# A change to a kernel

A Trainium2 kernel in Tile for eight cores. Each change is traced through the code before it is run; then its result is given, and at the end why.

## The inputs

From the reference program:

~~~python
kernel_name = 'mk_adj_resnorm_d2_adj_256_c4acf1'
~~~

The reference program's inputs, by name, type and shape, before any split over the cores:

~~~text
x: bfloat16 [128, 128, 256]
adj: bfloat16 [128, 128, 128]
L0_gnn_w_se: bfloat16 [3, 256]
L0_gnn_b_se: bfloat16 [3]
L0_gnn_conv1_w: bfloat16 [256, 256, 1]
L0_gnn_bn1_g: bfloat16 [256]
L0_gnn_bn1_b: bfloat16 [256]
L0_gnn_bn1_m: bfloat16 [256]
L0_gnn_bn1_v: bfloat16 [256]
L0_gnn_conv2_w: bfloat16 [256, 256, 17]
L0_gnn_bn2_g: bfloat16 [256]
L0_gnn_bn2_b: bfloat16 [256]
L0_gnn_bn2_m: bfloat16 [256]
L0_gnn_bn2_v: bfloat16 [256]
L0_gnn_w_msg: bfloat16 [256, 256]
L0_gnn_b_msg: bfloat16 [256]
L0_gnn_w_ih: bfloat16 [768, 512]
L0_gnn_b_ih: bfloat16 [768]
L0_gnn_w_hh: bfloat16 [768, 256]
L0_gnn_b_hh: bfloat16 [768]
L1_gnn_weight: bfloat16 [256, 256]
L1_gnn_bias: bfloat16 [256]
~~~

## The kernel

This version passes the check below.

~~~python
import concourse.bass as bass
import concourse.tile as tile
from concourse import mybir
BF = mybir.dt.bfloat16
F32 = mybir.dt.float32
AF = mybir.ActivationFunctionType
OP = mybir.AluOpType
EPS = 1e-5
LV = 2
Q = 1 << LV
MB = 128 // Q
PADM = 8 // Q
M = MB + 2 * PADM
NB = 16
GB = 4
NG = NB // GB
GROUPS = [(0, 4), (4, 4), (8, 4), (12, 2), (14, 2)]
TAPS = 17
def bitrev(v):
    r = 0
    for _ in range(LV):
        r = (r << 1) | (v & 1)
        v >>= 1
    return r
def input_shard_spec():
    a = ("core_a", "core_b", "hbm")
    return {"x": (a, None, None), "adj": (a, None, None)}
def fir_leaves(taps, phases, sub, depth):
    if depth == 0:
        return [(taps, phases[0])]
    a, b = taps[0::2], taps[1::2]
    s = [t | (b[i] if i < len(b) else frozenset()) for i, t in enumerate(a)]
    e, o = phases[0::2], phases[1::2]
    ze = e[1:] + [(e[0][0], e[0][1] + 1)]
    d0 = lambda: [sub(u, v) for u, v in zip(e, o)]
    d2 = lambda: [sub(u, v) for u, v in zip(ze, o)]
    return (fir_leaves(a, d0(), sub, depth - 1) + fir_leaves(s, o, sub, depth - 1)
            + fir_leaves(b, d2(), sub, depth - 1))
def kernel(tc, ins, outs):
    nc = tc.nc
    V, G, A, T = nc.vector, nc.gpsimd, nc.scalar, nc.tensor
    ins = {k: v[tuple(slice(None) for _ in v.shape)] for k, v in ins.items()}
    out = outs[0][:, :, :]
    x, adj = ins["x"], ins["adj"]
    groups = [list(range(8))]
    from contextlib import ExitStack
    with ExitStack() as es:
        cp = es.enter_context(tc.tile_pool(name="const", bufs=1))
        wk = es.enter_context(tc.tile_pool(name="work", bufs=2))
        w1 = es.enter_context(tc.tile_pool(name="work1", bufs=1))
        big = es.enter_context(tc.tile_pool(name="big", bufs=1))
        pcv = es.enter_context(tc.tile_pool(name="pcv", bufs=3, space=bass.MemoryType.PSUM))
        pm = es.enter_context(tc.tile_pool(name="pm", bufs=5, space=bass.MemoryType.PSUM))
        def bank(name):
            return pm.tile([128, 512], F32, name=name, tag="mm")
        def bankb(name):
            return pm.tile([128, 1024], BF, name=name, tag="mm")
        xs = [cp.tile([128, GB, 256], BF, name=f"xs{g}") for g in range(NG)]
        adjn = cp.tile([128, NB, 128], BF, name="adjn")
        w1n = cp.tile([128, 2, 256], BF, name="w1n")
        wmn = cp.tile([128, 2, 256], BF, name="wmn")
        w2n = big.tile([128, 2, 256 * TAPS], BF, name="w2n", offset=0)
        wihn = cp.tile([128, 6, 512], BF, name="wihn")
        whhn = cp.tile([128, 6, 256], BF, name="whhn")
        wL = cp.tile([128, 2, 256], BF, name="wL")
        wsen = cp.tile([3, 256], BF, name="wsen")
        rows = cp.tile([32, 128], BF, name="rows")
        bmsg = cp.tile([128, 256], BF, name="bmsg")
        bL = cp.tile([128, 256], BF, name="bL")
        bse = cp.tile([128, 3], BF, name="bse")
        S, C = nc.sync, nc.scalar
        ident = cp.tile([128, 128], BF, name="ident")
        V.memset(ident[:], 1.0)
        G.affine_select(out=ident[:], in_=ident[:], compare_op=OP.is_equal, fill=0.0, base=0,
                        pattern=[[-1, 128]], channel_multiplier=1)
        G.dma_start(out=wsen[:], in_=ins["L0_gnn_w_se"])
        r = 0
        rowof = {}
        for nm in ("bn1_g", "bn1_b", "bn1_m", "bn1_v", "bn2_g", "bn2_b", "bn2_m", "bn2_v", "b_ih", "b_hh"):
            t = ins["L0_gnn_" + nm]
            n = t.shape[0] // 128
            rowof[nm] = r
            C.dma_start(out=rows[r:r + n, :], in_=t.rearrange("(t p) -> t p", p=128))
            r += n
        nrow = r
        def ldx(g):
            S.dma_start(out=xs[g][:], in_=x[GB * g:GB * g + GB].rearrange("b n d -> n b d"))
        ldx(0)
        S.dma_start(out=w1n[:], in_=ins["L0_gnn_conv1_w"].rearrange("(t p) i k -> p t (i k)", p=128))
        ldx(1)
        ldx(2)
        ldx(3)
        w2src = ins["L0_gnn_conv2_w"].rearrange("(t p) i k -> p t (i k)", p=128)
        def ldw2(h):
            for t in range(2):
                sl = slice(h * 128 * TAPS, (h + 1) * 128 * TAPS)
                S.dma_start(out=w2n[:, t, sl], in_=w2src[:, t, sl])
        ldw2(0)
        S.dma_start(out=wmn[:], in_=ins["L0_gnn_w_msg"].rearrange("(t p) i -> p t i", p=128))
        ldw2(1)
        S.dma_start(out=bmsg[:], in_=ins["L0_gnn_b_msg"].unsqueeze(0).to_broadcast([128, 256]))
        S.dma_start(out=bse[:], in_=ins["L0_gnn_b_se"].unsqueeze(0).to_broadcast([128, 3]))
        S.dma_start(out=adjn[:], in_=adj.rearrange("b n m -> n b m"))
        S.dma_start(out=whhn[:], in_=ins["L0_gnn_w_hh"].rearrange("(t p) i -> p t i", p=128))
        S.dma_start(out=wihn[:], in_=ins["L0_gnn_w_ih"].rearrange("(t p) i -> p t i", p=128))
        S.dma_start(out=wL[:], in_=ins["L1_gnn_weight"].rearrange("(t p) o -> p t o", p=128))
        S.dma_start(out=bL[:], in_=ins["L1_gnn_bias"].unsqueeze(0).to_broadcast([128, 256]))
        perm = cp.tile([128, 128], BF, name="perm")
        V.tensor_copy(perm[:].rearrange("p (q m) -> p q m", m=MB)[:, 0], ident[:, 0::Q])
        for q in range(1, Q):
            V.tensor_copy(perm[:].rearrange("p (q m) -> p q m", m=MB)[:, q], ident[:, bitrev(q)::Q])
        invp = cp.tile([128, 128], BF, name="invp")
        pi_ = bankb("pinv")
        T.transpose(pi_[:, 0:128], perm[:], ident[:])
        V.tensor_copy(invp[:], pi_[:, 0:128])
        mhalf = cp.tile([128, 8], F32, name="mhalf")
        V.memset(mhalf[:], -0.5)
        hp = cp.tile([128, 2, Q, NB, M], BF, name="hp")
        for kt in range(2):
            v = hp[:, kt].rearrange("p q b m -> p (q b) m")
            V.memset(v[:, :, 0:PADM], 0.0)
            V.memset(v[:, :, PADM + MB:M], 0.0)
        vec = cp.tile([128, nrow], F32, name="vec")
        sc = {k: (cp.tile([128, 2], F32, name="scale" + k), cp.tile([128, 2], F32, name="bias" + k)) for k in "12"}
        brz = cp.tile([128, 4], F32, name="brz")
        def vc(nm, n=2, off=0):
            return vec[:, rowof[nm] + off:rowof[nm] + off + n]
        def stage_vec():
            pv = bankb("pv")
            T.transpose(pv[:, 0:nrow], rows[0:nrow, :], ident[0:nrow, 0:nrow])
            V.tensor_copy(vec[:], pv[:, 0:nrow])
            for k in ("1", "2"):
                s_, b_ = sc[k]
                V.tensor_scalar(s_[:], vc(f"bn{k}_v"), EPS, None, OP.add)
                G.tensor_tensor(s_[:], s_[:], mhalf[:, 0:2], OP.pow)
                V.tensor_tensor(s_[:], s_[:], vc(f"bn{k}_g"), OP.mult)
                V.tensor_tensor(b_[:], s_[:], vc(f"bn{k}_m"), OP.mult)
                V.tensor_tensor(b_[:], vc(f"bn{k}_b"), b_[:], OP.subtract)
            V.tensor_tensor(brz[:], vc("b_ih", 4), vc("b_hh", 4), OP.add)
            V.tensor_scalar(brz[:, 0:2], brz[:, 0:2], 0.5, None, OP.mult)
            V.tensor_scalar(brz[:, 2:4], brz[:, 2:4], -0.5, None, OP.mult)
        evac_ctr = [0]
        def evac(o, i):
            evac_ctr[0] += 1
            if evac_ctr[0] % 2:
                A.copy(o, i)
            else:
                V.tensor_copy(o, i)
        def wtrans(dst, nat, n_ot, n_kt):
            for kt in range(n_kt):
                for o0 in range(0, n_ot, 8):
                    n = min(8, n_ot - o0)
                    p = bankb("wt")
                    for j in range(n):
                        T.transpose(p[:, 128 * j:128 * j + 128], nat[:, o0 + j, 128 * kt:128 * kt + 128], ident[:])
                    evac(dst[:, kt, 128 * o0:128 * (o0 + n)], p[:, 0:128 * n])
        w1T = cp.tile([128, 2, 256], BF, name="w1T")
        wmT = cp.tile([128, 2, 256], BF, name="wmT")
        wseT = cp.tile([128, 2, 4], BF, name="wseT")
        wihT = cp.tile([128, 4, 768], BF, name="wihT")
        whhT = cp.tile([128, 2, 768], BF, name="whhT")
        def stage_wse():
            pse = bankb("pse")
            for kt in range(2):
                T.transpose(pse[:, 4 * kt:4 * kt + 3], wsen[:, 128 * kt:128 * kt + 128], ident[0:3, 0:3])
            V.tensor_copy(wseT[:, :, 0:3], pse[:, 0:8].rearrange("p (k c) -> p k c", c=4)[:, :, 0:3])
        xT = cp.tile([128, 2, NB * 128], BF, name="xT")
        xT2 = cp.tile([128, 2, NB * 128], BF, name="xT2")
        adjT = cp.tile([128, NB, 128], BF, name="adjT")
        nmpT = cp.tile([128, 2, NB * 128], BF, name="nmpT")
        tabL = cp.tile([128, NB, 32], BF, name="tabL")
        tabR = cp.tile([128, NB, 32], BF, name="tabR")
        RBs = [cp.tile([128, 512], BF, name=f"RB{i}") for i in range(2)]
        for t_ in RBs:
            G.memset(t_[:], 0.0)
        V.memset(tabL[:], 0.0)
        V.memset(tabR[:], 0.0)
        V.memset(tabL[:, :, 14:16], -1.0)
        V.memset(tabR[:, :, 12:14], 1.0)
        def stage_x(g):
            p = bankb("px")
            for kt in range(2):
                for b in range(GB):
                    T.transpose(p[:, 512 * kt + 128 * b:512 * kt + 128 * b + 128],
                                xs[g][:, b, 128 * kt:128 * kt + 128], perm[:])
            sl = slice(512 * g, 512 * g + 512)
            V.tensor_copy(xT[:, :, sl], p[:].rearrange("p (k c) -> p k c", k=2))
            G.tensor_scalar(xT2[:, :, sl], xT[:, :, sl], 2.0, 0.0, OP.mult, OP.add)
        def stage_c1(g):
            sl = slice(512 * g, 512 * g + 512)
            for ot in range(2):
                p = bank("pc1")
                for kt in range(2):
                    T.matmul(p[:], lhsT=w1T[:, kt, 128 * ot:128 * ot + 128], rhs=xT[:, kt, sl],
                             start=(kt == 0), stop=(kt == 1))
                A.activation(hp[:, ot, :, GB * g:GB * g + GB, PADM:PADM + MB].rearrange("p q b m -> p b q m"),
                             p[:].rearrange("p (b q m) -> p b q m", q=Q, b=GB), AF.Relu,
                             bias=sc["1"][1][:, ot:ot + 1], scale=sc["1"][0][:, ot:ot + 1])
        msgs = {}
        def stage_s():
            ps = bank("ps")
            for b in range(NB):
                for kt in range(2):
                    T.matmul(ps[:, 4 * b:4 * b + 3], lhsT=xT[:, kt, 128 * b:128 * b + 128], rhs=wseT[:, kt, 0:3],
                             start=(kt == 0), stop=(kt == 1))
            s = w1.tile([128, NB, 3], F32, name="s")
            s2 = w1.tile([128, NB, 3], F32, name="s2")
            sq = w1.tile([128, NB, 1], F32, name="sq")
            V.tensor_tensor(s[:], ps[:, 0:4 * NB].rearrange("p (b c) -> p b c", c=4)[:, :, 0:3],
                            bse[:].unsqueeze(1).to_broadcast([128, NB, 3]), OP.add)
            tl, tr = tabL[:], tabR[:]
            V.tensor_copy(tr[:, :, 0:3], s[:])
            V.tensor_tensor(tr[:, :, 6:9], s[:], tr[:, :, 0:3], OP.subtract)
            V.tensor_copy(tr[:, :, 3:6], tr[:, :, 0:3])
            V.tensor_copy(tr[:, :, 9:12], tr[:, :, 6:9])
            for c, o in ((0, 0), (3, 6), (6, 0), (9, 6)):
                V.tensor_scalar(tl[:, :, c:c + 3], tr[:, :, o:o + 3], 2.0, None, OP.mult)
            V.tensor_tensor(s2[:], s[:], s[:], OP.mult)
            V.tensor_tensor(sq[:], s2[:, :, 0:1], s2[:, :, 1:2], OP.add)
            V.tensor_tensor(sq[:], sq[:], s2[:, :, 2:3], OP.add)
            V.tensor_copy(tr[:, :, 14:15], sq[:])
            V.tensor_tensor(tr[:, :, 15:16], sq[:], tr[:, :, 14:15], OP.subtract)
            V.tensor_scalar(tl[:, :, 12:14], tr[:, :, 14:16], -1.0, None, OP.mult)
        def stage_msg(g):
            ap_ = wk.tile([128, GB, Q, MB], BF, name="ap_")
            for q in range(Q):
                G.tensor_copy(ap_[:, :, q], adjn[:, GB * g:GB * g + GB, bitrev(q)::Q])
            p = bankb("pa")
            for b in range(GB):
                T.transpose(p[:, 128 * b:128 * b + 128], ap_[:, b].rearrange("p q m -> p (q m)"), ident[:])
            A.copy(adjT[:, GB * g:GB * g + GB].rearrange("p b n -> p (b n)"), p[:, 0:512])
            tl, tr = tabL[:, GB * g:GB * g + GB], tabR[:, GB * g:GB * g + GB]
            pt = bankb("pt")
            T.transpose(pt[:, 0:128], tl.rearrange("p b c -> p (b c)"), ident[:])
            T.transpose(pt[:, 128:256], tr.rearrange("p b c -> p (b c)"), invp[:])
            LT = wk.tile([128, 128], BF, name="LT")
            V.tensor_copy(LT[:], pt[:, 0:128])
            RB = RBs[g % 2]
            for b in range(GB):
                A.copy(RB[32 * b:32 * b + 32, 128 * b:128 * b + 128], pt[32 * b:32 * b + 32, 128:256])
            pd = bank("pd")
            T.matmul(pd[:], lhsT=LT[:], rhs=RB[:], start=True, stop=True)
            ex = wk.tile([128, 512], BF, name="ex")
            A.activation(ex[:], pd[:], AF.Exp)
            at = wk.tile([128, GB, 128], BF, name="at")
            G.tensor_tensor(at[:].rearrange("p b n -> p (b n)"), ex[:],
                            adjT[:, GB * g:GB * g + GB].rearrange("p b n -> p (b n)"), OP.mult)
            msg = wk.tile([128, GB, 256], BF, name="msg")
            for h in range(GB // 2):
                p = bank("pm_")
                for b2 in range(2):
                    for kt in range(2):
                        T.matmul(p[:, 256 * b2:256 * b2 + 256], lhsT=xT[:, kt, 128 * (GB * g + 2 * h + b2):128 * (GB * g + 2 * h + b2 + 1)],
                                 rhs=wmT[:, kt], start=(kt == 0), stop=(kt == 1))
                V.tensor_tensor(msg[:, 2 * h:2 * h + 2], p[:].rearrange("p (b d) -> p b d", b=2),
                                bmsg[:].unsqueeze(1).to_broadcast([128, 2, 256]), OP.add)
            V.tensor_scalar(msg[:], msg[:], 0.0, None, OP.max)
            msgs[g] = (msg, at)
        def stage_nmp(g):
            msg, at = msgs[g]
            for dt in range(2):
                p = bank("pn")
                for b in range(GB):
                    T.matmul(p[:, 128 * b:128 * b + 128], lhsT=msg[:, b, 128 * dt:128 * dt + 128],
                             rhs=at[:, b].rearrange("p (m h j) -> p j h m", h=2, j=2), start=True, stop=True)
                A.copy(nmpT[:, dt, 512 * g:512 * g + 512], p[:])
        slots = {}
        def add_slot(s):
            slots[s] = len(slots)
        for k in range(TAPS):
            add_slot(frozenset([k]))
        for k in range(0, 16, 2):
            add_slot(frozenset([k, k + 1]))
        for k in range(0, 16, 4):
            add_slot(frozenset([k, k + 2]))
        for k in range(0, 16, 4):
            add_slot(frozenset([k + 1, k + 3]))
        for k in range(0, 16, 4):
            add_slot(frozenset([k, k + 1, k + 2, k + 3]))
        NS = len(slots)
        w2T = cp.tile([128, 2, NS, 256], BF, name="w2T")
        def stage_w2(kt):
            for k0 in range(0, TAPS, 4):
                n = min(4, TAPS - k0)
                p = bankb("w2")
                for k in range(n):
                    for ot in range(2):
                        nat = w2n[:, ot].rearrange("p (i k) -> p i k", k=TAPS)
                        T.transpose(p[:, 256 * k + 128 * ot:256 * k + 128 * ot + 128],
                                    nat[:, 128 * kt:128 * kt + 128, k0 + k], ident[:])
                evac(w2T[:, kt, k0:k0 + n].rearrange("p k o -> p (k o)"), p[:, 0:256 * n])
            W = w2T[:, kt]
            V.tensor_tensor(W[:, 17:25], W[:, 0:16:2], W[:, 1:16:2], OP.add)
            V.tensor_tensor(W[:, 25:29], W[:, 0:16:4], W[:, 2:16:4], OP.add)
            G.tensor_tensor(W[:, 29:33], W[:, 1:16:4], W[:, 3:16:4], OP.add)
            V.tensor_tensor(W[:, 33:37], W[:, 17:25:2], W[:, 18:25:2], OP.add)
        sig = []
        def stage_pre(b0, nb):
            cache = {}
            n = [0]
            def ap(view):
                t, sh = view
                return t, sh
            def sub(u, v):
                key = (u, v)
                if key in cache:
                    return cache[key]
                (ku, su), (kv, sv) = u, v
                lu, lv = lens[ku] - su, lens[kv] - sv
                ln = min(lu, lv)
                sig.append(wk.tile([128, 2, nb, M], BF, name=f"sig{n[0]}"))
                k = ("s", len(sig) - 1)
                lens[k] = ln
                n[0] += 1
                (G if n[0] % 3 == 0 else V).tensor_tensor(
                    src(k)[:, :, :, 0:ln], src(ku)[:, :, :, su:su + ln], src(kv)[:, :, :, sv:sv + ln], OP.subtract)
                cache[key] = (k, 0)
                return cache[key]
            lens = {("h", p): M for p in range(Q)}
            def src(k):
                if k[0] == "h":
                    return hp[:, :, bitrev(k[1]), b0:b0 + nb, :]
                return sig[k[1]][:]
            lv = fir_leaves([frozenset([k]) for k in range(TAPS)], [(("h", p), 0) for p in range(Q)], sub, LV)
            return [(taps, lambda kt, i, k=k, sh=sh: src(k)[:, kt, :, sh + i:sh + i + MB])
                    for taps, (k, sh) in lv]
        xcT = {}
        def stage_conv(g, ot, leaves):
            b0, nb = GROUPS[g]
            W_, LW = 128 * nb, nb * MB
            cs = slice(128 * b0, 128 * b0 + W_)
            if ot == 0:
                xcT[g] = wk.tile([128, 2, W_], BF, name="xc")
            xc = xcT[g]
            m1 = wk.tile([128, 3, LW], F32, name="m1")
            u = wk.tile([128, 3, 2, LW], BF, name="u")
            for j1 in (0, 2, 1):
                pc = pcv.tile([128, 512], F32, name="pc")
                for j2 in (0, 2, 1):
                    taps, view = leaves[3 * j1 + j2]
                    o = pc[:, LW * j2:LW * j2 + LW].rearrange("p (b m) -> p b m", m=MB)
                    mm = [(i, kt) for kt in range(2) for i in range(len(taps))]
                    for c, (i, kt) in enumerate(mm):
                        T.matmul(o, lhsT=w2T[:, kt, slots[taps[i]], 128 * ot:128 * ot + 128],
                                 rhs=view(kt, i), start=(c == 0), stop=(c == len(mm) - 1))
                A.copy(m1[:, j1], pc[:, LW:2 * LW])
                pj = pc[:, 0:4 * LW].rearrange("p (h c) -> p h c", c=2 * LW)[:, :, 0:LW]
                V.tensor_tensor(u[:, j1], pj, m1[:, j1].unsqueeze(1).to_broadcast([128, 2, LW]), OP.add)
            v = wk.tile([128, W_], BF, name="v")
            vv = v[:].rearrange("p (b q m) -> p q b m", q=Q, m=MB)
            uv = u[:].rearrange("p a h (b m) -> p (a h) b m", m=MB)
            V.tensor_tensor(vv, uv[:, 0:4], uv[:, 2:6], OP.add)
            v2 = wk.tile([128, W_], BF, name="v2")
            V.scalar_tensor_tensor(v2[:], v[:], sc["2"][0][:, ot:ot + 1], xT[:, ot, cs], OP.mult, OP.add)
            A.activation(xc[:, ot], v2[:], AF.Relu, bias=sc["2"][1][:, ot:ot + 1])
        yT_t = {}
        gst = {}
        def stage_gate(g):
            b0, nb = GROUPS[g]
            W_ = 128 * nb
            cs = slice(128 * b0, 128 * b0 + W_)
            def mm(p, c0, parts):
                ks = []
                if "h" in parts:
                    ks += [(whhT[:, kt], xT[:, kt, cs]) for kt in range(2)]
                if "i" in parts:
                    ks += [(wihT[:, 2 + kt], nmpT[:, kt, cs]) for kt in range(2)]
                    ks += [(wihT[:, kt], xcT[g][:, kt]) for kt in range(2)]
                for c, (w, r_) in enumerate(ks):
                    T.matmul(p, lhsT=w[:, c0:c0 + 128], rhs=r_, start=(c == 0), stop=(c == len(ks) - 1))
            yT = wk.tile([128, 2, W_], BF, name="yT")
            yT_t[g] = yT
            rr = wk.tile([128, 2, W_], BF, name="rr")
            zz = wk.tile([128, 2, W_], BF, name="zz")
            nn = wk.tile([128, 2, W_], BF, name="nn")
            tt = wk.tile([128, 2, W_], F32, name="tt")
            for ot in range(2):
                p = bank("pr")[:, 0:W_]
                mm(p, 128 * ot, "hi")
                A.activation(rr[:, ot], p, AF.Tanh, bias=brz[:, ot:ot + 1], scale=0.5)
                V.tensor_scalar(rr[:, ot], rr[:, ot], 0.5, 0.5, OP.mult, OP.add)
            for ot in range(2):
                p = bank("ph")[:, 0:W_]
                mm(p, 512 + 128 * ot, "h")
                V.scalar_tensor_tensor(tt[:, ot], p, vc("b_hh", 1, 4 + ot), rr[:, ot], OP.add, OP.mult)
            gst[g] = (mm, yT, rr, zz, nn, tt, cs, W_)
        def stage_gate2(g):
            mm, yT, rr, zz, nn, tt, cs, W_ = gst[g]
            for ot in range(2):
                p = bank("pi")[:, 0:W_]
                mm(p, 512 + 128 * ot, "i")
                V.tensor_tensor(tt[:, ot], p, tt[:, ot], OP.add)
                A.activation(nn[:, ot], tt[:, ot], AF.Tanh, bias=vc("b_ih", 1, 4 + ot))
            for ot in range(2):
                p = bank("pz")[:, 0:W_]
                mm(p, 256 + 128 * ot, "hi")
                A.activation(zz[:, ot], p, AF.Tanh, bias=brz[:, 2 + ot:3 + ot], scale=-0.5)
            V.tensor_scalar(zz[:], zz[:], 0.5, 0.5, OP.mult, OP.add)
            V.tensor_tensor(nn[:], nn[:], xT[:, :, cs], OP.subtract)
            V.tensor_tensor(nn[:], nn[:], zz[:], OP.mult)
            V.tensor_tensor(yT[:], xT2[:, :, cs], nn[:], OP.add)
        wLc = cp.tile([128, 2, 256], BF, name="wLc")
        def stage_wL():
            ones = cp.tile([128, 128], BF, name="ones")
            V.memset(ones[:], 1.0 / 256)
            p = bank("pw")
            for kt in range(2):
                T.matmul(p[:, 0:256], lhsT=ones[:], rhs=wL[:, kt], start=(kt == 0), stop=(kt == 1))
            for kt in range(2):
                V.scalar_tensor_tensor(wLc[:, kt], p[:, 0:256], -1.0, wL[:, kt], OP.mult, OP.add)
        def rstd_of(mv, nb, name):
            ve = wk.tile([128, nb], F32, name=name + "v")
            rs = wk.tile([128, nb], F32, name=name)
            nm = wk.tile([128, nb], F32, name=name + "n")
            V.tensor_scalar(ve[:], mv[:, :, 1], EPS, None, OP.add)
            G.tensor_tensor(rs[:], ve[:], mhalf[:, 0:nb], OP.pow)
            V.scalar_tensor_tensor(nm[:], mv[:, :, 0], -1.0, rs[:], OP.mult, OP.mult)
            return rs, nm
        ost = {}
        def stage_out(g):
            b0, nb = GROUPS[g]
            last = g == len(GROUPS) - 1
            yT = yT_t[g]
            py = bankb("py")
            for b in range(nb):
                for kt in range(2):
                    T.transpose(py[:, 256 * b + 128 * kt:256 * b + 128 * kt + 128],
                                yT[:, kt, 128 * b:128 * b + 128], ident[:])
            st = wk.tile([128, nb, 6], F32, name="st")
            mv = wk.tile([128, nb, 2], F32, name="mv")
            for b in range(nb):
                V.bn_stats(st[:, b], py[:, 256 * b:256 * b + 256])
                V.bn_aggr(mv[:, b], st[:, b])
            rs, nm = rstd_of(mv, nb, "rs")
            x1 = wk.tile([128, nb, 256], BF, name="x1")
            su = wk.tile([128, nb, 256], BF, name="su")
            for h in range(nb // 2):
                p = bank("pp")
                for b2 in range(2):
                    b = 2 * h + b2
                    for kt in range(2):
                        T.matmul(p[:, 256 * b2:256 * b2 + 256], lhsT=yT[:, kt, 128 * b:128 * b + 128],
                                 rhs=wLc[:, kt], start=(kt == 0), stop=(kt == 1))
                for b2 in range(2):
                    b = 2 * h + b2
                    A.activation(su[:, b], p[:, 256 * b2:256 * b2 + 256], AF.Copy, scale=rs[:, b:b + 1])
                    A.activation(x1[:, b], py[:, 256 * b:256 * b + 256], AF.Identity, bias=nm[:, b:b + 1],
                                 scale=rs[:, b:b + 1])
                (V if last else G).tensor_tensor(x1[:, 2 * h:2 * h + 2], x1[:, 2 * h:2 * h + 2],
                                                 bL[:].unsqueeze(1).to_broadcast([128, 2, 256]), OP.add)
            ost[g] = (x1, su)
        def stage_outb(g):
            b0, nb = GROUPS[g]
            x1, su = ost[g]
            st2 = wk.tile([128, nb, 6], F32, name="st2")
            mv2 = wk.tile([128, nb, 2], F32, name="mv2")
            oN = wk.tile([128, nb, 256], BF, name="oN")
            for h in range(nb // 2):
                p = bank("po")
                for b2 in range(2):
                    b = 2 * h + b2
                    T.matmul(p[:, 256 * b2:256 * b2 + 256], lhsT=adjT[:, b0 + b], rhs=su[:, b],
                             start=True, stop=False)
                    T.matmul(p[:, 256 * b2:256 * b2 + 256], lhsT=invp[:], rhs=x1[:, b],
                             start=False, stop=True)
                for b2 in range(2):
                    b = 2 * h + b2
                    V.bn_stats(st2[:, b], p[:, 256 * b2:256 * b2 + 256])
                    V.bn_aggr(mv2[:, b], st2[:, b])
                rs2, nm2 = rstd_of(mv2[:, 2 * h:2 * h + 2], 2, "rt")
                for b2 in range(2):
                    b = 2 * h + b2
                    A.activation(oN[:, b], p[:, 256 * b2:256 * b2 + 256], AF.Identity, bias=nm2[:, b2:b2 + 1],
                                 scale=rs2[:, b2:b2 + 1])
            ev = big.tile([128, 8, nb * 256], BF, name=f"ev{nb}", offset=0)
            with tc.collective(replica_groups=groups, shared_outs=[ev[:]], sems=1) as cc:
                (recv,) = cc.sems
                cc.remote_dma_broadcast_einops(ev[:], oN[:].rearrange("p b d -> p (b d)"), remote_sem=recv,
                                               repeat="R p f -> S p R f")
                cc.wait_inc(recv, 16, acquire=[ev[:]])
            dst = out.rearrange("(r b) n d -> r n b d", r=8)
            for r in range(8):
                S.dma_start(out=dst[r, :, b0:b0 + nb], in_=ev[:, r].rearrange("p (b d) -> p b d", b=nb))
        n = len(GROUPS)
        lv = {}
        with tc.manual_schedule(engines={mybir.EngineType.PE}):
            stage_x(0)
            wtrans(w1T, w1n, 2, 2)
            stage_x(1)
            stage_vec()
            stage_c1(0)
            stage_x(2)
            stage_c1(1)
            stage_x(3)
            stage_c1(2)
            stage_c1(3)
            stage_wse()
            stage_s()
            stage_w2(0)
            wtrans(wmT, wmn, 2, 2)
            stage_w2(1)
            lv[0] = stage_pre(*GROUPS[0])
            stage_conv(0, 0, lv[0])
            stage_msg(0)
            wtrans(whhT, whhn, 6, 2)
            stage_conv(0, 1, lv[0])
            stage_nmp(0)
            wtrans(wihT, wihn, 6, 4)
            stage_wL()
            nm = 1
            for g in range(n):
                if g + 1 < n:
                    lv[g + 1] = stage_pre(*GROUPS[g + 1])
                    stage_conv(g + 1, 0, lv[g + 1])
                if g:
                    stage_out(g - 1)
                if nm < NG:
                    stage_msg(nm)
                stage_gate(g)
                if g + 1 < n:
                    stage_conv(g + 1, 1, lv[g + 1])
                if g:
                    stage_outb(g - 1)
                if nm < NG:
                    stage_nmp(nm)
                    nm += 1
                stage_gate2(g)
            stage_out(n - 1)
            stage_outb(n - 1)
~~~

## The check

Each version is built for the chip and then run in the instruction-level simulator with its race detector on. The run must end, and the outputs must be finite and agree with the reference within bounds. A version can fail by a data race, a semaphore race, a deadlock, NaN or inf, wrong values, a read of memory that it has not written, or a refusal by the build. The simulator fills memory that was never written with NaN and refuses most reads of bytes that still belong to an earlier tile. Tile gives a tile its slot at its first write; tiles of one tag take their slots in the order in which the code first writes them, while other ready work may be reordered; a deadlock over slots is found when the kernel is built.

## Change 1, to the kernel above

~~~diff
--- before.py
+++ after.py
@@ -170,9 +170,6 @@
         nmpT = cp.tile([128, 2, NB * 128], BF, name="nmpT")
         tabL = cp.tile([128, NB, 32], BF, name="tabL")
         tabR = cp.tile([128, NB, 32], BF, name="tabR")
-        RBs = [cp.tile([128, 512], BF, name=f"RB{i}") for i in range(2)]
-        for t_ in RBs:
-            G.memset(t_[:], 0.0)
         V.memset(tabL[:], 0.0)
         V.memset(tabR[:], 0.0)
         V.memset(tabL[:, :, 14:16], -1.0)
@@ -196,7 +193,6 @@
                 A.activation(hp[:, ot, :, GB * g:GB * g + GB, PADM:PADM + MB].rearrange("p q b m -> p b q m"),
                              p[:].rearrange("p (b q m) -> p b q m", q=Q, b=GB), AF.Relu,
                              bias=sc["1"][1][:, ot:ot + 1], scale=sc["1"][0][:, ot:ot + 1])
-        msgs = {}
         def stage_s():
             ps = bank("ps")
             for b in range(NB):
@@ -221,48 +217,56 @@
             V.tensor_copy(tr[:, :, 14:15], sq[:])
             V.tensor_tensor(tr[:, :, 15:16], sq[:], tr[:, :, 14:15], OP.subtract)
             V.tensor_scalar(tl[:, :, 12:14], tr[:, :, 14:16], -1.0, None, OP.mult)
-        def stage_msg(g):
+        at = cp.tile([128, NB, 128], BF, name="at")
+        msg = cp.tile([128, NB, 256], BF, name="msg")
+        RB = cp.tile([128, NG, 512], BF, name="RB")
+        LT = cp.tile([128, NG, 128], BF, name="LT")
+        G.memset(RB[:], 0.0)
+        def stage_adj(g):
+            bs = slice(GB * g, GB * g + GB)
             ap_ = wk.tile([128, GB, Q, MB], BF, name="ap_")
             for q in range(Q):
-                G.tensor_copy(ap_[:, :, q], adjn[:, GB * g:GB * g + GB, bitrev(q)::Q])
+                G.tensor_copy(ap_[:, :, q], adjn[:, bs, bitrev(q)::Q])
             p = bankb("pa")
             for b in range(GB):
                 T.transpose(p[:, 128 * b:128 * b + 128], ap_[:, b].rearrange("p q m -> p (q m)"), ident[:])
-            A.copy(adjT[:, GB * g:GB * g + GB].rearrange("p b n -> p (b n)"), p[:, 0:512])
-            tl, tr = tabL[:, GB * g:GB * g + GB], tabR[:, GB * g:GB * g + GB]
+            A.copy(adjT[:, bs].rearrange("p b n -> p (b n)"), p[:, 0:512])
+        def stage_tab():
             pt = bankb("pt")
-            T.transpose(pt[:, 0:128], tl.rearrange("p b c -> p (b c)"), ident[:])
-            T.transpose(pt[:, 128:256], tr.rearrange("p b c -> p (b c)"), invp[:])
-            LT = wk.tile([128, 128], BF, name="LT")
-            V.tensor_copy(LT[:], pt[:, 0:128])
-            RB = RBs[g % 2]
+            for g in range(NG):
+                bs = slice(GB * g, GB * g + GB)
+                T.transpose(pt[:, 128 * g:128 * g + 128], tabL[:, bs].rearrange("p b c -> p (b c)"), ident[:])
+                T.transpose(pt[:, 512 + 128 * g:640 + 128 * g], tabR[:, bs].rearrange("p b c -> p (b c)"), invp[:])
+            V.tensor_copy(LT[:].rearrange("p g m -> p (g m)"), pt[:, 0:512])
             for b in range(GB):
-                A.copy(RB[32 * b:32 * b + 32, 128 * b:128 * b + 128], pt[32 * b:32 * b + 32, 128:256])
+                A.copy(RB[32 * b:32 * b + 32, :, 128 * b:128 * b + 128],
+                       pt[32 * b:32 * b + 32, 512:1024].rearrange("p (g n) -> p g n", g=NG))
+        def stage_dist(g):
             pd = bank("pd")
-            T.matmul(pd[:], lhsT=LT[:], rhs=RB[:], start=True, stop=True)
+            T.matmul(pd[:], lhsT=LT[:, g], rhs=RB[:, g], start=True, stop=True)
             ex = wk.tile([128, 512], BF, name="ex")
             A.activation(ex[:], pd[:], AF.Exp)
-            at = wk.tile([128, GB, 128], BF, name="at")
-            G.tensor_tensor(at[:].rearrange("p b n -> p (b n)"), ex[:],
-                            adjT[:, GB * g:GB * g + GB].rearrange("p b n -> p (b n)"), OP.mult)
-            msg = wk.tile([128, GB, 256], BF, name="msg")
+            bs = slice(GB * g, GB * g + GB)
+            G.tensor_tensor(at[:, bs].rearrange("p b n -> p (b n)"), ex[:],
+                            adjT[:, bs].rearrange("p b n -> p (b n)"), OP.mult)
+        def stage_msg(g):
+            bs = slice(GB * g, GB * g + GB)
             for h in range(GB // 2):
                 p = bank("pm_")
+                b0 = GB * g + 2 * h
                 for b2 in range(2):
                     for kt in range(2):
-                        T.matmul(p[:, 256 * b2:256 * b2 + 256], lhsT=xT[:, kt, 128 * (GB * g + 2 * h + b2):128 * (GB * g + 2 * h + b2 + 1)],
+                        T.matmul(p[:, 256 * b2:256 * b2 + 256], lhsT=xT[:, kt, 128 * (b0 + b2):128 * (b0 + b2 + 1)],
                                  rhs=wmT[:, kt], start=(kt == 0), stop=(kt == 1))
-                V.tensor_tensor(msg[:, 2 * h:2 * h + 2], p[:].rearrange("p (b d) -> p b d", b=2),
+                V.tensor_tensor(msg[:, b0:b0 + 2], p[:].rearrange("p (b d) -> p b d", b=2),
                                 bmsg[:].unsqueeze(1).to_broadcast([128, 2, 256]), OP.add)
-            V.tensor_scalar(msg[:], msg[:], 0.0, None, OP.max)
-            msgs[g] = (msg, at)
+            V.tensor_scalar(msg[:, bs], msg[:, bs], 0.0, None, OP.max)
         def stage_nmp(g):
-            msg, at = msgs[g]
             for dt in range(2):
                 p = bank("pn")
                 for b in range(GB):
-                    T.matmul(p[:, 128 * b:128 * b + 128], lhsT=msg[:, b, 128 * dt:128 * dt + 128],
-                             rhs=at[:, b].rearrange("p (m h j) -> p j h m", h=2, j=2), start=True, stop=True)
+                    T.matmul(p[:, 128 * b:128 * b + 128], lhsT=msg[:, GB * g + b, 128 * dt:128 * dt + 128],
+                             rhs=at[:, GB * g + b].rearrange("p (m h j) -> p j h m", h=2, j=2), start=True, stop=True)
                 A.copy(nmpT[:, dt, 512 * g:512 * g + 512], p[:])
         slots = {}
         def add_slot(s):
@@ -500,30 +504,37 @@
             wtrans(wmT, wmn, 2, 2)
             stage_w2(1)
             lv[0] = stage_pre(*GROUPS[0])
+            stage_tab()
+            stage_msg(0)
             stage_conv(0, 0, lv[0])
-            stage_msg(0)
+            stage_msg(1)
+            for g in range(NG):
+                stage_adj(g)
             wtrans(whhT, whhn, 6, 2)
+            for g in range(NG):
+                stage_dist(g)
             stage_conv(0, 1, lv[0])
             stage_nmp(0)
             wtrans(wihT, wihn, 6, 4)
+            stage_msg(2)
+            stage_nmp(1)
             stage_wL()
-            nm = 1
             for g in range(n):
                 if g + 1 < n:
                     lv[g + 1] = stage_pre(*GROUPS[g + 1])
                     stage_conv(g + 1, 0, lv[g + 1])
                 if g:
                     stage_out(g - 1)
-                if nm < NG:
-                    stage_msg(nm)
+                if g == 0:
+                    stage_msg(3)
                 stage_gate(g)
                 if g + 1 < n:
                     stage_conv(g + 1, 1, lv[g + 1])
+                if g == 0:
+                    stage_nmp(2)
+                    stage_nmp(3)
                 if g:
                     stage_outb(g - 1)
-                if nm < NG:
-                    stage_nmp(nm)
-                    nm += 1
                 stage_gate2(g)
             stage_out(n - 1)
             stage_outb(n - 1)
~~~

### Trace

1. The hunks in order.
 - Hunk 1 removes `RBs`, two `const` tiles of [128, 512] BF, and their `G.memset`.
 - Hunk 2 removes `msgs = {}`.
 - Hunk 3 adds `at`, `msg`, `RB` and `LT` as `const` tiles over all 16 batches or 4 groups, with a `G.memset(RB[:], 0.0)`. It splits `stage_msg` into `stage_adj`, `stage_tab`, `stage_dist` and `stage_msg`. `stage_nmp` indexes by `GB * g + b`. The `work` tags `LT`, `at` and `msg` vanish; `ap_` and `ex` stay.
 - Hunk 4 reorders the PE program: tab, msg(0), conv, msg(1), four adj, whh transposes, four dist, conv, nmp(0), wih, msg(2), nmp(1). msg(3), nmp(2) and nmp(3) come in trip g == 0.

2. Are the new names written before they are read? `stage_tab` writes `LT` whole from `pt[:, 0:512]`. `RB` is zeroed, then its diagonal blocks are copied. `stage_dist(g)` reads `LT[:, g]` and `RB[:, g]` after `stage_tab`. `at[:, bs]` is written in dist 0..3, all before `stage_nmp(0)`. `msg` for group 0 is written by msg(0); msg(1) and msg(2) precede nmp(1) and nmp(2); msg(3) precedes nmp(3) in trip 0. Each read has its writer earlier in the code.

3. Is `pt` fully written? For g = 0 the writes are columns 0:128 and 512:640; for g = 1, 128:256 and 640:768; for g = 3, 384:512 and 896:1024. All 1024 BF columns (2048 bytes, one bank) are covered. Each transpose has an even count, unit step and a 4-byte aligned start, so the two-slot pairing is harmless. These BF transposes overwrite and never accumulate, so sharing the bank loses nothing.

4. Do the block copies pick the same values? For b = 1 the copy takes partitions 32:64 and columns 512:1024 viewed as [32, 4, 128] into `RB[32:64, :, 128:256]`. For g = 2 that is columns 768:896, the tabR transpose of group 2. The old code took the same partitions of `pt[.., 128:256]` for its own group. The shapes agree, ScalarE may read PSUM, and the output is SBUF. The blocks off the diagonal stay zero.

5. Operands of the distance matmul: `LT[:, g]` is [128, 128], `RB[:, g]` is [128, 512], the output is 512 fp32, one bank. `ex` is in SBUF and the GpSimd product reads only SBUF. These are legal.

6. Order against consumers. `stage_gate(0)` reads `nmpT` columns 0:512 from nmp(0). `stage_gate(1)` reads 512:1024 from nmp(1). Groups 2, 3 and 4 start at batches 8, 12 and 14, written by nmp(2) and nmp(3) in trip 0. `stage_outb(0)` reads `adjT` in trip 1, after all adj calls. `stage_adj` writes `adjT` before `stage_dist` reads it. The rotation of tag `mm` over five banks never asks for more than `pt`, `pa`, `pd`, `pm_` or `pn` one after another, each evacuated by a copy or add without waiting on a later PE instruction. In `stage_out`, `py` stays live with `pp`, as before, and msg(3) does not fall inside it. No cycle over slots appears.

7. Space. Does the growth fit? Bytes per partition, rounded to 32, for `const` before the change:
 - xs 8192, adjn 4096, w1n and wmn 2048, wihn 6144, whhn 3072, wL 1024: 24576.
 - wsen 512, rows 256, bmsg and bL 1024, bse 32, ident, perm and invp 768, mhalf 32: 2624, giving 27200.
 - hp is 2·4·16·36·2 = 9216, giving 36416. vec 128, four scale/bias tiles 128, brz 32: 36704.
 - w1T and wmT 2048, wseT 32, wihT 6144, whhT 3072: 48000.
 - xT and xT2 16384, adjT 4096, nmpT 8192, tabL and tabR 2048, RBs 2048: 80768.
 - w2T: NS = 17+8+4+4+4 = 37, so 2·37·256·2 = 37888, giving 118656. wLc 1024 and ones 256: 119936.

8. Pool `big` at offset 0: w2n is 2·4352·2 = 17408; ev4 is 16384 and ev2 8192 at the same offset, so 17408 counts once. Pool `work1`: 192 + 192 + 64 = 448.

9. Pool `work`, one buffer of each tag before the change: ap_ 1024, LT 256, ex 1024, at 1024, msg 2048 make 5376. `stage_pre` makes 4 subtractions at the first level and 2 in each of 3 branches, 10 distinct keys, each 2·4·36·2 = 576: 5760. xc 2048, m1 1536, u 1536, v 1024, v2 1024: 7168. yT, rr, zz, nn 8192 and tt 4096: 12288. st and st2 192, mv and mv2 64, six rstd tiles 192: 448. x1, su and oN: 6144. The sum is 37184, times bufs=2 is 74368.

10. Total before: 119936 + 17408 + 448 + 74368 = 212160. The Trainium skill's SBUF page gives 224 KiB active per partition on trn2 less a 16 KiB descriptor scratch, about 208 KiB or 212992 bytes. The passing version fits with 832 bytes to spare, so the count and the limit agree.

11. Change in bytes. Removed: RBs 2048 in `const`, and (256 + 1024 + 2048)·2 = 6656 in `work`, together 8704. Added in `const`: at 16·128·2 = 4096, msg 16·256·2 = 8192, RB 4·512·2 = 4096, LT 4·128·2 = 1024, together 17408. Net growth is 8704. The new total is 220864, which is 7872 bytes over 212992.

12. Could anything absorb this? Every `const` tile has its own name and therefore its own tag and slot, and no remaining tag was shrunk. `xs`, `adjn` and the natural weights keep their slots though dead later. Only the tiles in `big` share an address across tags, and they are untouched. Leaving out all rounding changes the sum by some hundred bytes, far less than 7872. The total would fit if the whole 224 KiB (229376) were open to tiles, yet the carveout is reserved.

13. Weighing. The dataflow of the split stages is sound: coverage of `pt`, zeroing of `RB`, and order of `at`, `msg` and `nmpT` all close. The space sum does not close: the tile pools need about 215.7 KiB where about 208 KiB is available. That would be met at allocation, before anything runs and on every schedule. The forecast is a refusal by the build for lack of SBUF space; the remaining doubt is the exact limit.

Verdict before the run: the build refuses it (chance of passing: 10 in 100).

### Result

The version was refused by the build.

~~~text
ValueError: Not enough space for pool "big" with 17 kb per partition, max_allocated=0 in MemoryType.SB. There was 9.15625 kb per partition left
Pool allocated at kernel.py:61
~~~

## Trying a fix

Steps 7 to 12 found it: step 11's growth leaves 9.15625 kb (9376 bytes) for "big", whose `w2n` needs 17 kb (17408), 8032 short. `msg`, 8192 bytes, is live between the last use of `w2n` and the first write of `ev`, so it can share their bytes.

~~~diff
--- before.py
+++ after.py
@@ -219,5 +219,5 @@
             V.tensor_scalar(tl[:, :, 12:14], tr[:, :, 14:16], -1.0, None, OP.mult)
         at = cp.tile([128, NB, 128], BF, name="at")
-        msg = cp.tile([128, NB, 256], BF, name="msg")
+        msg = big.tile([128, NB, 256], BF, name="msg", offset=0)
         RB = cp.tile([128, NG, 512], BF, name="RB")
         LT = cp.tile([128, NG, 128], BF, name="LT")
~~~

Moving `msg` leaves 17568 bytes for the unchanged 17408 of "big", 160 to spare. In code order `stage_w2(1)` precedes `stage_msg(0)`, and `stage_nmp(3)` precedes `stage_outb(0)`, so overlap waits point backwards. The new risk is the peers' write into `ev` over `msg`, which must be held until this core's last matmul on `msg`; `w2n` was already covered that way. A pass is likely, though the margin is thin. Chance of passing: 86 in 100.

The patched version passed the check.

The run confirms that `msg` at offset 0 of "big" lets the pools fit and that its overlap with `w2n` and `ev` passes; the patched version was not run on a chip. The patch cures the fault. It gives up freedom of order: `msg` waits for the last use of `w2n`, and `ev` for that of `msg`. `at` could likewise lie in "big" above `msg`, for a wider margin; no run tested that.

## Why change 1 failed

The rule that decides the case comes from the message: a pool must fit whole in what the other pools leave. The sizes come from the code. Before the change, `at`, `msg` and `LT` rotated through two `work` buffers each and `RBs` held two tiles for four groups, which left 18080 bytes where 17408 were needed.

On a chip. The build refuses this version, so no program exists and nothing reaches a chip.

The trace in hindsight. The space sum of steps 7 to 11 decided it, with the right cause; the net growth of 8704 and the 17408 of `big` recount exactly. Step 10 is false in "fits with 832 bytes to spare": the message gives 9376 + 8704 - 17408 = 672. Step 11's 7872 is right against 212992, but the shortfall that the message gives is 17408 - 9376 = 8032. Both are 160 bytes off, because the trace's tile total and the message together imply a budget of 212832; what takes the 160 is not printed. That budget bears out step 12: the whole 224 KiB is not open to tiles. Step 6 is false in one detail without effect: `pd` is evacuated by `A.activation(ex[:], pd[:], AF.Exp)`, not by a copy or add. The soundness of the split stages, which step 13 asserts, is borne out by the patched version, which keeps them and passed.

To carry over. When a change turns rotating per-group tiles into full-size `const` tiles, add up the bytes per partition gained against `bufs` times the bytes freed, and compare the net with the room the passing kernel had.
